# A change to a kernel

A Trainium2 kernel in raw Bass. Each change is traced through the code before it is run; then its result is given, and at the end why.

## The inputs

From the reference program:

~~~python
kernel_name = 'mk_conv_attn_hybrid_d2_conv_nchw256_r4_57004c'
~~~

The reference program's inputs, by name, type and shape:

~~~text
x: float32 [8, 64, 56, 56]
L0_conv_weight: float32 [64, 576]
L1_attn_Wq: float32 [64, 64]
L1_attn_bq: float32 [64]
L1_attn_Wk: float32 [64, 64]
L1_attn_bk: float32 [64]
L1_attn_Wv: float32 [64, 64]
L1_attn_bv: float32 [64]
L1_ffn_gate_w: float32 [64, 16]
L1_ffn_gate_b: float32 [16]
L1_ffn_w1: float32 [16, 64, 128]
L1_ffn_w2: float32 [16, 64, 128]
L1_ffn_w3: float32 [16, 128, 64]
~~~

## The kernel

This version passes the check below. Parts that the changes do not touch are left out, as marked.

~~~python
import concourse.bass as bass
from concourse import mybir
from contextlib import ExitStack
f32 = mybir.dt.float32
f32r = mybir.dt.float32r
i32 = mybir.dt.int32
u32 = mybir.dt.uint32
ALU = mybir.AluOpType
ACT = mybir.ActivationFunctionType
AX = mybir.AxisListType
BATCHES, CHANNELS, SIDE = 8, 64, 56
TOKENS = SIDE * SIDE
ROWS = 8
CHUNK = ROWS * SIDE
CHUNKS = TOKENS // CHUNK
ALL = BATCHES * CHUNKS
TILE = 112
PER = CHUNK // TILE
TILES = TOKENS // TILE
# ... lines 20 to 22 left out
EXPERTS, HIDDEN, TOP = 16, 128, 2
SLOTS = 128
SORTED_MOST = TOP * TOKENS // SLOTS + EXPERTS - 1
SLICE = -(-SORTED_MOST // CHUNKS)
PAIRS = SLICE // 2
SORTED_TILES = SLICE * CHUNKS
DIGIT = EXPERTS.bit_length() - 1
LAST_PAIRS = -(-(SORTED_MOST - SLICE * (CHUNKS - 1)) // 2)
ALL_PAIRS = PAIRS * (CHUNKS - 1) + LAST_PAIRS
FX_PARTS = ((0, 3), (3, PAIRS))
# ... lines 33 to 53 stand in the diff
GROUP = 4
Z_AFTER = 2
PROBS = 6
SHIFT = 26
# ... lines 58 to 63 stand in the diff
    def __call__(self, instruction, apart=False):
        instruction.then_inc(self.sem, 1)
        self.count += 1
        (wait_apart if apart else type(self.engine).wait_ge)(self.engine, self.sem, ONE + self.start + self.count)
class At:
    def __init__(self, u, c):
        self.u, self.c, self.static = u, c, isinstance(c, int)
        self.n = CHUNKS * u + c
        self.attends = 0 <= u < BATCHES
        self.ahead = self.attends and not (u == BATCHES - 1 and self.static and c == CHUNKS - 1)
# ... lines 74 to 113 stand in the diff
    sorted_x = [scratch(f"sorted_x{p}", (2 * ALL_PAIRS * SLOTS, 2 * CHANNELS)) for p in range(2)]
    sorted_y = [scratch(f"sorted_y{p}", (2 * ALL_PAIRS * SLOTS, CHANNELS)) for p in range(2)]
    kept = scratch("kept", (ALL, TILE, PER * CHANNELS))
    x_v = x.rearrange("b c h w -> b c (h w)")
    out_v = out.rearrange("b c h w -> b c (h w)")
    ctx = ExitStack()
    with ctx:
        def sb(name, shape, dt=f32):
            return ctx.enter_context(nc.sbuf_tensor(name, shape, dt))
# ... lines 123 to 126 left out
        before = sb("before", [TILE, TILE])
# ... lines 128 to 143 left out
        w12 = [sb(f"w12_{part}", [128, EXPERTS, 2 * HIDDEN], f32r) for part in ("hi", "lo")]
        w3s = sb("w3s", [HIDDEN, EXPERTS, CHANNELS])
# ... lines 146 to 151 left out
            sb(f"gn_{n}", [128, 1]) for n in ("mean", "d", "q", "e", "var", "rstd", "bias")]
# ... lines 153 to 174 left out
        xn2 = sb("xn2", [TILE, TILES, 2, CHANNELS], f32r)
# ... lines 176 to 182 left out
        gates = sb("gates", [TILE, 4, 2, TILES])
# ... lines 184 to 198 left out
        slot = sb("slot", [TILE, 4, TOP, TILES], u32)
        fx = sb("fx", [SLOTS, SLICE, 2, CHANNELS])
        fxT = sb("fxT", [128, 2 * SLOTS], f32r)
        th = sb("th", [SLOTS, 2, HIDDEN])
# ... lines 203 to 215 stand in the diff
        ps_m = [pb(f"ps_m{i}", [128, 512]) for i in range(2)]
        ps_o = pb("ps_o", [128, 512])
        ps_x = pb("ps_x", [128, 512])
# ... lines 219 to 221 left out
        names = """weights_in w12_in w_twice wt_done wt_ready aug_link aug_ready qk_prod_done qk_hi_ready qk_ready consts pool_chain
            w12_link w12_ready image_in w3_in x_st_in stats_done gn_link gn_mean_ready gn_mean_done gn_dev_ready gn_var_done
            gn_var_ready gn_rstd_ready gn_scale_ready xh_in xg_ready border_ready
            conv_done xconv_ready tt_done tok_ready ln_link ln_var ln_rstd xn_link xn_ready xt_done
            q_done q_ready k_ready
            qa_ready max_done max_red maxneg_ready shiftT_done shift_ready s_done p_ready pv_done
# ... lines 228 to 235 stand in the diff
        def cols(c):
            return bass.ds(c * CHUNK, CHUNK)
        def tiles(c):
            return bass.ds(c * PER, PER)
# ... lines 240 to 246 left out
        def _(sp):
            sp.wait_ge(started, 1)
# ... lines 249 to 260 left out
            for half in range(2):
                sp.dma_start(gate_s[64 * half:64 * half + 64, :], gate_w).then_inc(s["weights_in"], 16)
            def load_halo(b, c, count):
                wait_apart(sp, s["xconv_ready"], ONE + count)
                for half in range(2):
                    rows = halo(At(b - 1, c), half)
                    first = c * ROWS - 1 + half + rows.start
# ... lines 268 to 270 left out
                for half in range(2):
                    sp.dma_start(x_now[64 * half:64 * half + 64, :],
                                 x_v[b, :, bass.ds(c * CHUNK + half * (CHUNK // 2), CHUNK // 2)]).then_inc(s["xh_in"], 16)
            def load_slice(at, part):
                nxt = At(at.next_u, at.next_c) if at.static else None
                active, b, c, count = (at.active("experts"), at.batch("experts"), at.chunk("experts") + 1, PAIRS) \
                    if nxt is None else \
                    (nxt.active("experts"), nxt.batch("experts"), nxt.chunk("experts"), nxt.pair_count())
# ... lines 279 to 295 stand in the diff
                    wait_apart(sp, s["stats_done"], ONE + n)
# ... lines 297 to 307 stand in the diff
                    load_halo(0, 0, 0)
                if at.u == -1:
                    for pair in [at.c, at.c + 1] if at.static and at.c == CHUNKS - 1 else [at.c]:
                        wait_apart(sp, s["w12_ready"], ONE + pair)
                        for half in range(2):
                            for m, w in enumerate((w1, w2)):
                                sp.dma_start((th, up)[m][64 * half:64 * half + 64],
                                             w[bass.ds(pair * 2, 2)].rearrange("e c h -> c e h")).then_inc(s["w12_in"], 16)
                if at.active("post"):
                    r = at.index("post")
                    wait_apart(sp, s["o_used"], ONE + r + 1)
                    sp.dma_start(kept[bass.ds(r, 1)].rearrange("a p c -> (a p) c"),
                                 t_now[:].rearrange("p a c -> p (a c)")).then_inc(s["t_out_dma"], 16)
                if at.active("pre") and following is not None:
# ... lines 322 to 356 stand in the diff
            chain = Link(pool, s["pool_chain"], 0)
            chain(g.memset(ident[:], 0.0))
# ... lines 359 to 384 left out
            chain(g.memset(wk_a[:, 0, 0:1], 0.0))
            chain(g.memset(w_out[:], 0.0))
# ... lines 387 to 427 stand in the diff
            def norm2(at):
# ... lines 429 to 437 stand in the diff
            iterations(pool, body)
        @block.scalar
        def _(act):
            a = nc.scalar
            act.wait_ge(started, 1)
            def normed(at):
                n = at.index("pre")
                act.wait_ge(s["gn_scale_ready"], ONE + at.batch("pre") + 1)
# ... lines 446 to 455 left out
                a.activation(tok_held[:], tok[:, tiles(at.c), :], ACT.Copy).then_inc(s["held"], 1)
            def tokens(at):
                n = at.index("pre")
                if at.attends:
                    act.wait_ge(s["held"], ONE + at.n + 1)
# ... lines 461 to 464 left out
            def turned(at):
                n = at.index("pre")
                act.wait_ge(s["xt_done"], ONE + n + 1)
                a.activation(k_a[at.batch("pre") % 2][:, cols(at.c)], ps_y[:, 0:CHUNK], ACT.Copy).then_inc(s["k_ready"], 1)
            def turned2(at):
# ... lines 470 to 473 left out
            def gate_exp(at):
                r = at.index("post")
# ... lines 476 to 483 stand in the diff
            def expert(at, name, pair):
                f = at.pairs_before() + pair
                if name == "fx":
                    act.wait_ge(s["fx_t_done"], ONE + f + 1)
                    act.wait_ge(s["h_done"], ONE + f)
                    a.activation(fxT[:], ps_z[:, 0:2 * SLOTS], ACT.Copy).then_inc(s["fxT_ready"], 1)
# ... lines 490 to 496 stand in the diff
                    act.wait_ge(s["y_done"], ONE + f)
                    a.activation(hidT[:], (ps_z if at.attends else ps_m[0])[:, 0:2 * SLOTS], ACT.Copy).then_inc(s["ht_ready"], 1)
# ... lines 499 to 510 stand in the diff
                    .then_inc(s["qa_ready"], 1)
            def next_shift(n):
                wait_apart(act, s["shiftT_done"], ONE + n + 1)
# ... lines 514 to 519 stand in the diff
                        a.activation(prob[(at.n * TILES + i) % PROBS][:], ps_s[i % 2][0:TILE, 0:CHUNK], ACT.Exp).then_inc(s["p_ready"], 1)
                    if i == Z_AFTER and at.active("post"):
                        act.wait_ge(s["pv_done"], ONE + at.index("post") * TILES + TILES)
                        act.wait_ge(s["outp_done"], ONE + at.index("post"))
                        a.activation(z_s[:], ps_o[:, 0:CHUNK], ACT.Copy).then_inc(s["z_ready"], 1)
# ... lines 525 to 533 stand in the diff
                        next_shift(at.n + 1)
                if at.u == -1 and at.static and at.c == CHUNKS - 1:
                    next_queries(0)
                    next_shift(0)
            iterations(act, body)
        @block.vector
        def _(dve):
# ... lines 541 to 582 left out
            def stats(at):
# ... lines 584 to 624 left out
            def norm1(at):
                n = at.index("pre")
                dve.wait_ge(s["tok_ready"], ONE + n + 1)
                layer_norm(Link(dve, s["ln_link"], n * 5), tok[:, tiles(at.c), :], "ln_var", ln_c, ln_s)
# ... lines 629 to 639 left out
            def next_queries(n):
                dve.wait_ge(s["qa_ready"], ONE + n + 1)
                here = bass.ds(n % 2, 1)
# ... lines 643 to 654 left out
            def attended(at):
# ... lines 656 to 658 left out
                dve.wait_ge(s["held"], ONE + r + 1)
# ... lines 660 to 668 left out
            def norm2(at):
                r = at.index("post")
                dve.wait_ge(s["o_used"], ONE + r + 1)
# ... lines 672 to 679 stand in the diff
                link(v.tensor_tensor(ln2_c[:], ln2_c[:], ln2_s[:, 3, :].unsqueeze(2).to_broadcast([TILE, PER, CHANNELS]),
                                     ALU.mult))
                link(v.tensor_copy(hi, ln2_c[:]))
                v.tensor_tensor(lo, ln2_c[:], hi.bitcast(f32), ALU.subtract).then_inc(s["r_xn_ready"], 1)
            def gate(at):
                r, b, here = at.index("post"), at.batch("post"), tiles(at.chunk("post"))
                dve.wait_ge(s["logit_done"], ONE + r + 1)
                link = Link(dve, s["r_link"], r * 4)
                v.tensor_tensor(logit[:], ps_y[0:TILE, 0:PER * EXPERTS].rearrange("p (t e) -> p t e", e=EXPERTS),
                                gate_bb[:].unsqueeze(1).to_broadcast([TILE, PER, EXPERTS]), ALU.add)\
                    .then_inc(s["logit_used"], 1)
                wait_apart(dve, s["logit_used"], ONE + r + 1)
# ... lines 692 to 704 left out
            def gates_of(at):
                r, b, here = at.index("post"), at.batch("post"), tiles(at.chunk("post"))
# ... lines 707 to 725 left out
                v.tensor_tensor(flat3(upto), flat3(upto), ps_y[0:TILE, 0:EXPERTS * TILES], ALU.add).then_inc(s["rank_ready"], 1)
# ... lines 727 to 759 left out
            route_links = {}
            def expert(at, name, pair):
# ... lines 762 to 794 stand in the diff
                        reduces(at.n + 1, range(done, reach))
                        done = reach
# ... lines 797 to 805 stand in the diff
                        route_pick(b)
                    if routes and i in ROUTE:
                        ROUTE[i](b, link)
                    if i == NEXT_QUERIES and at.ahead:
                        next_queries(at.n + 1)
                    if i == MAX_TO and at.ahead:
                        max_total(at.n + 1)
                assert not routes or link.count == 25, link.count
                if at.u == -1 and at.static and at.c == CHUNKS - 1:
                    next_queries(0)
                    reduces(0, range(TILES))
                    max_total(0)
                    expert_weights(CHUNKS)
            iterations(dve, body)
        @block.tensor
        def _(pe):
# ... lines 822 to 869 left out
            def weigh(n, u, first):
                if first == 0:
                    pe.wait_ge(s["z_ready"], ONE + n)
                for i in range(first, first + GROUP):
                    pe.wait_ge(s["p_ready"], ONE + n * TILES + (i + 1))
# ... lines 875 to 877 left out
            class Bank:
                def __init__(self):
                    self.readers = []
                def take(self, *readers):
                    for name, count in self.readers:
# ... lines 883 to 888 stand in the diff
                pe.wait_ge(s["xg_ready"], ONE + n + 1)
                pe.wait_ge(s["border_ready"], ONE + edges(n))
# ... lines 891 to 898 left out
            def tokens(at):
                n = at.index("pre")
                bank_y.take(("tok_ready", n + 1))
                wait_apart(pe, s["xconv_ready"], ONE + n + 1)
# ... lines 903 to 905 left out
            def turned(at):
# ... lines 907 to 919 left out
            def attended(at):
# ... lines 921 to 927 left out
            def turned2(at):
# ... lines 929 to 934 left out
            def gate(at):
                r = at.index("post")
                bank_y.take(("logit_used", r + 1))
                for j in range(PER):
# ... lines 939 to 946 stand in the diff
                    last = t.transpose(ps_y[:, j * TILE:(j + 1) * TILE], t_out[:, j, :], ident[0:TILE, 0:TILE])
                last.then_inc(s["c_t_done"], 1)
            def mean(at):
# ... lines 950 to 967 left out
            picked = {}
            def expert(at, name, pair):
                f = at.pairs_before() + pair
                if name == "fx":
                    if pair == FX_PARTS[0][0]:
                        pe.wait_ge(s["fx_a_in"], ONE + (at.index("experts") + 1) * 16)
                    if pair == FX_PARTS[1][0]:
                        pe.wait_ge(s["fx_b_in"], ONE + (at.batch("experts") * (CHUNKS - 1) + at.chunk("experts") + 1) * 16)
                    if pair == 0:
                        pe.wait_ge(s["w3_in"], ONE + 16)
                        pe.wait_ge(s["experts_ready"], ONE + at.batch("experts") + 1)
# ... lines 979 to 982 left out
                    last.then_inc(s["fx_t_done"], 1)
                    for part, (first, last) in enumerate(FX_PARTS):
                        if pair == first:
                            code = pe.value_load(
# ... lines 987 to 1000 stand in the diff
                    (bank_z if at.attends else bank_turn).take(("ht_ready", f + 1))
                    pe.wait_ge(s["hid_ready"], ONE + f + 1)
# ... lines 1003 to 1005 left out
                    last.then_inc(s["ht_done"], 1)
                elif name == "down":
                    (bank_x if at.attends else bank_down).take(("fy_ready", f + 1))
# ... lines 1009 to 1032 stand in the diff
                    reach = max_reach(i)
                    if at.ahead:
                        maxima(at.n + 1, at.next_u, range(done, min(done + 1, reach)))
                    first = i - 1 - GROUP
                    if i % GROUP == 1 and first >= 0 and at.attends:
                        weigh(at.n, at.u, first)
                    if i == 1 and at.active("post"):
                        weigh(at.index("post"), at.batch("post"), TILES - GROUP)
                    if at.ahead:
                        maxima(at.n + 1, at.next_u, range(min(done + 1, reach), reach))
                        done = reach
                    if i == NEXT_QUERIES and at.ahead:
                        queries(at.n + 1, at.next_u, at.next_c)
# ... lines 1046 to 1054 stand in the diff
                    if routes and i == 15:
                        route_total(at.batch("post"))
                    if routes and i == 16:
                        route_rank(at.batch("post"))
                if at.u == -1 and at.static and at.c == CHUNKS - 1:
                    queries(0, 0, 0)
                    maxima(0, 0, range(TILES))
                    bank_y.take()
                    shift(0)
# ... lines 1064 to 1068 left out
def kernel(**inputs):
# ... lines 1070 to 1074 left out
    for name in INPUTS:
        a = np.ascontiguousarray(inputs[name])
        arrays[f"in_{name}"] = a
        args.append(nc.dram_tensor(f"in_{name}", a.shape, mybir.dt.from_np(a.dtype), kind="ExternalInput").ap())
    args.append(nc.dram_tensor("out_x", (BATCHES, CHANNELS, SIDE, SIDE), f32, kind="ExternalOutput").ap())
    build(nc, *args)
    return run_bass_kernel_spmd(nc, [arrays], core_ids=[0]).results[0]["out_x"]
~~~

## The check

Each version is built for the chip and then run in the instruction-level simulator with its race detector on. The run must end, and the outputs must be finite and agree with the reference within bounds. A version can fail by a data race, a semaphore race, a deadlock, NaN or inf, wrong values, a read of memory that it has not written, or a refusal by the build. The simulator fills memory that was never written with NaN and refuses most reads of bytes that still belong to an earlier tile.

## Change 1, to the kernel above

~~~diff
--- before.py
+++ after.py
@@ -33,21 +33,22 @@
 OCOLS = CHANNELS + 1
 GN_EPS, LN_EPS = 1e-5, 1e-5
 ONE = 1
-ZEROS = 2 * 16 * CHUNKS
+ROWS_MOVED = 16 * TOP * PER
 assert SLICE % 2 == 0 and TOKENS % CHUNK == 0 and 0 < LAST_PAIRS <= FX_PARTS[0][1]
-LAG = {"pre": -CHUNKS, "post": 1, "scatter": 1 + CHUNKS, "experts": 1 + 2 * CHUNKS, "combine": 1 + 3 * CHUNKS}
+LAG = {"pre": -CHUNKS, "post": 1, "experts": CHUNKS + 4}
+SCATTERS = ((0,), (1, 2, 3), (4, 5, 6), (), (), (), ())
+COMBINES = {4: (0, 1), 5: (2, 3), 6: (4, 5), 7: (6,)}
+COMBINE_AT, COMBINED_AT = (11, 19), (12, 21)
+LAST = ALL + 2 * CHUNKS
 STEPS = [(2, "pre", "normed"),
          (4, "post", "attended"), (4, "post", "residual"), (4, "post", "norm2"), (4, "pre", "conv"), (4, "pre", "convolved"),
          (6, "held", "hold"), (7, "pre", "tokens"), (7, "post", "apply2"), (8, "post", "turned2"), (8, "pre", "norm1"),
          (10, "post", "gate"), (11, "post", "picked"), (12, "post", "gate_exp"), (12, "pre", "apply1"),
-         (13, "post", "gates"), (14, "pre", "turned"), (19, "combine", "combine"), (21, "combine", "combined"), (21, "stats", "stats"),
+         (13, "post", "gates"), (14, "pre", "turned"), (21, "stats", "stats"),
          (22, "stats", "mean"), (23, "stats", "deviation"), (24, "stats", "variance"), (25, "stats", "scale")]
 EXPERT_STEPS = sorted(
     (at + 5 * g, order, name, g) for g in range(PAIRS) for at, order, name in
     ((1, 1, "fx"), (3, 3, "hidden"), (3, 4, "gated"), (5, 0, "turn"), (7, 2, "down")))
-EXPERT_STEPS_ALONE = sorted(
-    (at + 4 * g, order, name, g) for g in range(PAIRS) for at, order, name in
-    ((0, 0, "fx"), (3, 0, "hidden"), (3, 1, "gated"), (5, 0, "turn"), (8, 1, "down")))
 NEXT_QUERIES = 0
 KEYS = slice(1, CHANNELS)
 MAX_FROM, MAX_TO = 2, 25
@@ -58,6 +59,8 @@
 def wait_apart(engine, sem, value):
     engine.wait_ge(sem, value)
     engine.nop(nofuse=True)
+def moved(count, parity):
+    return (count + 1 - parity) // 2 * ROWS_MOVED
 class Link:
     def __init__(self, engine, sem, start):
         self.engine, self.sem, self.start, self.count = engine, sem, start, 0
@@ -74,40 +77,49 @@
         self.next_u = u + 1 if self.static and c == CHUNKS - 1 else u
         self.next_c = 0 if self.static and c == CHUNKS - 1 else c + 1
     def index(self, stage):
-        first = CHUNKS * self.u - LAG[stage] + (self.c if self.static else 1)
-        last = first if self.static else first + CHUNKS - 3
-        if last < 0:
-            return 0
-        if first >= ALL:
-            return ALL
-        return CHUNKS * self.u - LAG[stage] + self.c
+        return min(max(self.n - LAG[stage], 0), ALL)
     def active(self, stage):
         if stage == "held":
             return self.attends
         if stage == "stats":
             return 0 <= self.u + 2 < BATCHES
-        first = CHUNKS * self.u - LAG[stage] + (self.c if self.static else 1)
-        return 0 <= first < ALL
+        return 0 <= self.n - LAG[stage] < ALL
+    def scatters(self):
+        return [CHUNKS * (self.u - 1) + c for c in SCATTERS[self.c]] if 0 <= self.u - 1 < BATCHES else []
+    def combines(self):
+        image, place = (self.u - 3, 7) if self.c == 0 else (self.u - 2, self.c)
+        chunks = COMBINES[place] if place in COMBINES and 0 <= image < BATCHES else ()
+        return [(slot + len(COMBINE_AT) - len(chunks), CHUNKS * image + c) for slot, c in enumerate(chunks)]
+    def combined_before(self):
+        return sum(len(At(*divmod(n, CHUNKS)).combines()) for n in range(self.n))
     def batch(self, stage):
-        return (CHUNKS * self.u - LAG[stage] + (self.c if self.static else 1)) // CHUNKS
+        return (self.n - LAG[stage]) // CHUNKS
     def pair_count(self):
         return LAST_PAIRS if self.static and self.chunk("experts") == CHUNKS - 1 else PAIRS
     def pairs_before(self):
         index = self.index("experts")
-        if isinstance(index, int):
-            return index // CHUNKS * ALL_PAIRS + index % CHUNKS * PAIRS
-        return self.batch("experts") * ALL_PAIRS + self.chunk("experts") * PAIRS
+        return index // CHUNKS * ALL_PAIRS + index % CHUNKS * PAIRS
     def chunk(self, stage):
         return self.index(stage) - CHUNKS * self.batch(stage)
+def alone_pairs():
+    bodies = [At(*divmod(n, CHUNKS)) for n in range(ALL, ALL + LAG["experts"])]
+    return [(at, pair) for at in bodies for pair in range(at.pair_count())]
+def expert_steps(at):
+    if at.attends:
+        return [(i, name, at, pair) for i, _, name, pair in EXPERT_STEPS
+                if at.active("experts") and pair < at.pair_count()]
+    steps, pairs = [], alone_pairs()
+    here = [k for k, (mine, _) in enumerate(pairs) if mine.n == at.n]
+    if here and here[-1] == len(pairs) - 1:
+        here += [len(pairs) + k for k in range(3)]
+    for place, k in enumerate(here):
+        for name, behind in (("fx", 0), ("hidden", 1), ("gated", 1), ("down", 3), ("turn", 2)):
+            if 0 <= k - behind < len(pairs):
+                steps.append((1 + 4 * place, name) + pairs[k - behind])
+    return steps
 def iterations(engine, body):
-    for u in range(-2, BATCHES + 4):
-        if u == -2:
-            body(At(u, CHUNKS - 1))
-        elif u < BATCHES + 3:
-            for c in range(CHUNKS):
-                body(At(u, c))
-        else:
-            body(At(u, 0))
+    for n in range(-CHUNKS - 1, LAST + 1):
+        body(At(*divmod(n, CHUNKS)))
 def build(nc, x, conv_w, wq, bq, wk, bk, wv, bv, gate_w, gate_b, w1, w2, w3, out):
     def scratch(name, shape):
         return nc.dram_tensor(name, shape, f32, kind="Internal").ap()
@@ -203,13 +215,12 @@
         up = sb("up", [SLOTS, 2, HIDDEN])
         hid = sb("hid", [SLOTS, 2, HIDDEN])
         hidT = sb("hidT", [HIDDEN, 2 * SLOTS])
-        fy = sb("fy", [SLOTS, SLICE, CHANNELS])
+        fy = [sb(f"fy{p}", [SLOTS, SLICE, CHANNELS]) for p in range(2)]
         spare = (w3s[:].rearrange("p e c -> p (e c)"),
                  fx[:].rearrange("p t a c -> p (t a c)"))
         first_image = [at[:, half * CHUNK:(half + 1) * CHUNK] for at in spare for half in range(2)] + [z_s[:], xn2T[:], x_st[:]]
-        got1 = sb("got1", [TILE, PER, CHANNELS])
-        got2 = sb("got2", [TILE, PER, CHANNELS])
-        tc = sb("tc", [TILE, PER, CHANNELS])
+        got = [[sb(f"got{p}_{m}", [TILE, PER, CHANNELS]) for m in range(TOP)] for p in range(2)]
+        tc = [sb(f"tc{p}", [TILE, PER, CHANNELS]) for p in range(2)]
         t_out = sb("t_out", [TILE, PER, 128])
         out_s = sb("out_s", [CHANNELS, CHUNK])
         ps_s = [pb(f"ps_s{i}", [128, 512]) for i in range(2)]
@@ -228,8 +239,8 @@
             z_ready outp_done o_link o_used t_out_dma
             ln2_link r_var r_rstd xn2_link r_xn_ready r_t_done r_t_ready logit_done r_link gates_link logit_used gate_d_ready gate_e_ready
             gate_ready picks_ready total_done total_ready rank_done rank_ready rt_link slots_ready experts_ready
-            held scattered fx_a_in fx_b_in fx_t_done fxT_ready h_done th_ready f_link hid_ready ht_done
-            ht_ready y_done fy_ready fy_out gathered tc_in c_link c_ready c_t_done out_ready
+            held zeroed scattered0 scattered1 fx_a_in fx_b_in fx_t_done fxT_ready h_done th_ready f_link hid_ready ht_done
+            ht_ready y_done fy_ready fy_out gathered0 gathered1 tc_in0 tc_in1 c_link c_ready c_t_done out_ready
             stored""".split()
         s = {n: ctx.enter_context(nc.semaphore(n)) for n in names}
         block = ctx.enter_context(nc.Block())
@@ -279,17 +290,17 @@
                 first, last = FX_PARTS[part]
                 if active and first < count:
                     if part == 0:
-                        wait_apart(sp, s["scattered"], ZEROS + (b + 1) * (16 * TOP * TILES))
+                        for parity in range(2):
+                            wait_apart(sp, s[f"scattered{parity}"], moved((b + 1) * CHUNKS, parity))
                     if at.active("experts"):
                         wait_apart(sp, s["fx_t_done"], ONE + at.pairs_before() + min(last, at.pair_count()))
                     last = min(last, count)
                     sp.dma_start(fx[:, 2 * first:2 * last, :, :].rearrange("p t a c -> p t (a c)"),
                                  sorted_x[b % 2][bass.ds((c * SLICE + 2 * first) * SLOTS, 2 * (last - first) * SLOTS)]
                                  .rearrange("(t p) c -> p t c", p=SLOTS)).then_inc((s["fx_a_in"], s["fx_b_in"])[part], 16)
-            def store_out(at):
-                k = at.index("combine")
+            def store_out(k):
                 wait_apart(sp, s["out_ready"], ONE + k + 1)
-                sp.dma_start(out_v[at.batch("combine"), :, cols(at.chunk("combine"))], out_s[:]).then_inc(s["stored"], 16)
+                sp.dma_start(out_v[k // CHUNKS, :, cols(k % CHUNKS)], out_s[:]).then_inc(s["stored"], 16)
             def body(at, following=None):
                 if at.active("stats") and at.u > -2:
                     n = at.n + 2 * CHUNKS
@@ -297,11 +308,11 @@
                     for half in range(2):
                         sp.dma_start(x_st[64 * half:64 * half + 64, :], x_v[at.u + 2, :, cols(at.c)])\
                             .then_inc(s["x_st_in"], 16)
-                if at.active("combine"):
-                    k = at.index("combine")
-                    wait_apart(sp, s["c_ready"], ONE + k)
-                    sp.dma_start(tc[:].rearrange("p a c -> p (a c)"),
-                                 kept[bass.ds(k, 1)].rearrange("a p c -> (a p) c")).then_inc(s["tc_in"], 16)
+                for _, k in at.combines():
+                    if k >= 1:
+                        wait_apart(sp, s["c_ready"], ONE + k - 1)
+                    sp.dma_start(tc[k % 2][:].rearrange("p a c -> p (a c)"),
+                                 kept[bass.ds(k, 1)].rearrange("a p c -> (a p) c")).then_inc(s[f"tc_in{k % 2}"], 16)
                 if at.u == -2:
                     sp.wait_ge(s["stats_done"], ONE + CHUNKS)
                     sp.dma_start(w3s[:], w3.rearrange("e h c -> h e c")).then_inc(s["w3_in"], 16)
@@ -322,35 +333,26 @@
                     b, c = following
                     load_halo(b, c, at.index("pre") + 1)
                 load_slice(at, 0)
-                if at.active("combine") and at.attends:
-                    store_out(at)
                 load_slice(at, 1)
-                if at.active("combine") and not at.attends:
-                    store_out(at)
+                for _, k in at.combines():
+                    store_out(k)
                 if at.active("experts"):
                     many = 2 * at.pair_count()
                     wait_apart(sp, s["fy_ready"], ONE + at.pairs_before() + at.pair_count())
                     if at.batch("experts") >= 2:
-                        wait_apart(sp, s["gathered"], ZEROS + (at.batch("experts") - 1) * (16 * TOP * TILES))
+                        for parity in range(2):
+                            wait_apart(sp, s[f"gathered{parity}"], moved((at.batch("experts") - 1) * CHUNKS, parity))
                     sp.dma_start(sorted_y[at.batch("experts") % 2][bass.ds(at.chunk("experts") * (SLICE * SLOTS), many * SLOTS)]
-                                 .rearrange("(t p) c -> p t c", p=SLOTS), fy[:, 0:many, :]).then_inc(s["fy_out"], 16)
-            body(At(-2, CHUNKS - 1))
-            for u in range(-1, BATCHES + 4):
-                if u == BATCHES + 3:
-                    body(At(u, 0))
-                    break
-                body(At(u, 0), (u + 1, 1))
-                for c in range(1, CHUNKS - 2):
-                    body(At(u, c), (u + 1, c + 1))
-                five = At(u, CHUNKS - 2)
-                body(five, (u + 1, CHUNKS - 1))
-                body(At(u, CHUNKS - 1), (u + 2, 0) if u + 2 < BATCHES else None)
+                                 .rearrange("(t p) c -> p t c", p=SLOTS), fy[at.index("experts") % 2][:, 0:many, :]).then_inc(s["fy_out"], 16)
+            for n in range(-CHUNKS - 1, LAST + 1):
+                at, nxt = [At(*divmod(m, CHUNKS)) for m in (n, n + 1)]
+                body(at, (nxt.u + 1, nxt.c) if n >= -CHUNKS and nxt.u + 1 < BATCHES else None)
             sp.wait_ge(s["stored"], ONE + 16 * ALL)
         @block.gpsimd
         def _(pool):
             g = nc.gpsimd
             for n in names:
-                if n not in ("scattered", "gathered"):
+                if n not in ("zeroed", "scattered0", "scattered1", "gathered0", "gathered1"):
                     g.sem_inc(s[n], 1)
             g.sem_inc(started, 1)
             pool.wait_ge(started, 1)
@@ -387,41 +389,42 @@
             for half in range(2):
                 chain(g.memset(w_out[64 * half:64 * half + 1, CHANNELS:OCOLS], 1.0))
             chain(g.memset(t_out[:, :, CHANNELS:128], 0.0))
-            chain(g.memset(fy[:], 0.0))
+            chain(g.memset(fy[0][:], 0.0))
             g.memset(gn_q[:], 0.0).then_inc(s["consts"], 1)
             for p in range(2):
                 for c in range(CHUNKS):
                     many = min(SLICE, 2 * ALL_PAIRS - c * SLICE)
                     for half in range(2):
                         g.dma_start(sorted_x[p][c * SLICE * SLOTS:(c * SLICE + many) * SLOTS, half * CHANNELS:(half + 1) * CHANNELS]
-                                    .rearrange("(t p) c -> p t c", p=SLOTS), fy[:, 0:many, :])\
-                            .then_inc((s["scattered"], s["gathered"])[p], 16)
-            pool.wait_ge(s["scattered"], ZEROS + 0)
-            pool.wait_ge(s["gathered"], ZEROS + 0)
-            def scatter(at):
-                m, b = at.index("scatter"), at.batch("scatter")
+                                    .rearrange("(t p) c -> p t c", p=SLOTS), fy[0][:, 0:many, :])\
+                            .then_inc(s["zeroed"], 16)
+            pool.wait_ge(s["zeroed"], 4 * 16 * CHUNKS)
+            def scatter(m):
+                b, c = divmod(m, CHUNKS)
                 wait_apart(pool, s["slots_ready"], ONE + b + 1)
-                wait_apart(pool, s["scattered"], ZEROS + m * (16 * TOP * PER))
+                if m >= 2:
+                    wait_apart(pool, s[f"scattered{m % 2}"], m // 2 * ROWS_MOVED)
                 wait_apart(pool, s["r_xn_ready"], ONE + m + 1)
                 if b >= 2:
                     wait_apart(pool, s["fx_a_in"], ONE + (b - 1) * CHUNKS * 16)
                     wait_apart(pool, s["fx_b_in"], ONE + (b - 1) * (CHUNKS - 1) * 16)
-                for j in range(at.chunk("scatter") * PER, (at.chunk("scatter") + 1) * PER):
+                for j in range(c * PER, (c + 1) * PER):
                     for k in range(TOP):
                         g.indirect_dma_start(
                             out=sorted_x[b % 2], out_offset=bass.IndirectOffsetOnAxis(ap=slot[:, b % 4, k, j:j + 1], axis=0),
-                            in_=xn2[:, j, :, :].bitcast(f32).rearrange("p a c -> p (a c)"), in_offset=None).then_inc(s["scattered"], 16)
-            def gather(at):
-                k, b = at.index("combine"), at.batch("combine")
+                            in_=xn2[:, j, :, :].bitcast(f32).rearrange("p a c -> p (a c)"), in_offset=None).then_inc(s[f"scattered{m % 2}"], 16)
+            def gather(k):
+                b, c = divmod(k, CHUNKS)
                 wait_apart(pool, s["fy_out"], ONE + (b + 1) * CHUNKS * 16)
-                wait_apart(pool, s["c_ready"], ONE + k)
+                if k >= 1:
+                    wait_apart(pool, s["c_ready"], ONE + k - 1)
                 wait_apart(pool, s["slots_ready"], ONE + b + 1)
                 for j in range(PER):
-                    tile = at.chunk("combine") * PER + j
-                    for m, got in enumerate((got1, got2)):
+                    tile = c * PER + j
+                    for m in range(TOP):
                         g.indirect_dma_start(
-                            out=got[:, j, :], out_offset=None, in_=sorted_y[b % 2],
-                            in_offset=bass.IndirectOffsetOnAxis(ap=slot[:, b % 4, m, tile:tile + 1], axis=0)).then_inc(s["gathered"], 16)
+                            out=got[k % 2][m][:, j, :], out_offset=None, in_=sorted_y[b % 2],
+                            in_offset=bass.IndirectOffsetOnAxis(ap=slot[:, b % 4, m, tile:tile + 1], axis=0)).then_inc(s[f"gathered{k % 2}"], 16)
             def norm1(at):
                 wait_apart(pool, s["ln_var"], ONE + at.index("pre") + 1)
                 g.tensor_tensor(ln_s[:, 3, :], ln_s[:, 2, :], minus_half[0:TILE, :], ALU.pow).then_inc(s["ln_rstd"], 1)
@@ -429,9 +432,18 @@
                 wait_apart(pool, s["r_var"], ONE + at.index("post") + 1)
                 g.tensor_tensor(ln2_s[:, 3, :], ln2_s[:, 2, :], minus_half[0:TILE, :], ALU.pow).then_inc(s["r_rstd"], 1)
             def body(at):
-                for stage, name in (("scatter", scatter), ("post", norm2), ("pre", norm1), ("combine", gather)):
-                    if at.active(stage):
-                        name(at)
+                early = at.scatters() if at.c else []
+                early = early[:1] if at.attends else early
+                for m in early:
+                    scatter(m)
+                if at.active("post"):
+                    norm2(at)
+                if at.active("pre"):
+                    norm1(at)
+                for _, k in at.combines():
+                    gather(k)
+                for m in at.scatters()[len(early):]:
+                    scatter(m)
                 if at.active("stats") and at.static and at.c == CHUNKS - 1:
                     wait_apart(pool, s["gn_var_ready"], ONE + at.u + 3)
                     g.tensor_tensor(gn_rstd[:], gn_var[:], minus_half[:, 0:1], ALU.pow).then_inc(s["gn_rstd_ready"], 1)
@@ -476,8 +488,7 @@
                 act.wait_ge(s["gate_d_ready"], ONE + r + 1)
                 act.wait_ge(s["gate_ready"], ONE + r)
                 a.activation(gate_e[:], gate_d[:], ACT.Exp).then_inc(s["gate_e_ready"], 1)
-            def combined(at):
-                k = at.index("combine")
+            def combined(k):
                 act.wait_ge(s["c_t_done"], ONE + k + 1)
                 act.wait_ge(s["stored"], ONE + k * 16)
                 a.activation(out_s[:], ps_y[0:CHANNELS, 0:CHUNK], ACT.Copy).then_inc(s["out_ready"], 1)
@@ -490,7 +501,7 @@
                 elif name == "hidden":
                     act.wait_ge(s["h_done"], ONE + f + 1)
                     act.wait_ge(s["hid_ready"], ONE + f)
-                    a.activation(th[:], ps_x[:].rearrange("p (t m h) -> p t m h", t=2, m=2)[:, :, 0, :],
+                    a.activation(th[:], (ps_x if at.attends else ps_s[f % 2])[:].rearrange("p (t m h) -> p t m h", t=2, m=2)[:, :, 0, :],
                                  ACT.Tanh, scale=0.5).then_inc(s["th_ready"], 1)
                 elif name == "turn":
                     act.wait_ge(s["ht_done"], ONE + f + 1)
@@ -499,12 +510,12 @@
                 elif name == "down":
                     act.wait_ge(s["y_done"], ONE + f + 1)
                     if pair == 0:
-                        act.wait_ge(s["fy_out"], ONE + at.index("experts") * 16)
-                    a.activation(fy[:, 2 * pair:2 * pair + 2, :],
+                        act.wait_ge(s["fy_out"], ONE + max(at.index("experts") - 1, 0) * 16)
+                    a.activation(fy[at.index("experts") % 2][:, 2 * pair:2 * pair + 2, :],
                                  (ps_x if at.attends else ps_m[1])[:, 0:2 * CHANNELS].rearrange("p (t c) -> p t c", c=CHANNELS),
                                  ACT.Copy, scale=0.5).then_inc(s["fy_ready"], 1)
             events = {"normed": normed, "hold": hold, "tokens": tokens, "turned": turned,
-                      "turned2": turned2, "gate_exp": gate_exp, "combined": combined}
+                      "turned2": turned2, "gate_exp": gate_exp}
             def next_queries(n):
                 act.wait_ge(s["q_done"], ONE + n + 1)
                 a.activation(q_a[:, bass.ds(n % 2, 1), :].rearrange("p a c -> p (a c)"), ps_y[:, 0:CHUNK], ACT.Copy)\
@@ -514,6 +525,7 @@
                 a.activation(q_a[0:1, bass.ds(n % 2, 1), :].rearrange("p a c -> p (a c)"), ps_y[0:1, 0:CHUNK], ACT.Copy)\
                     .then_inc(s["shift_ready"], 1)
             def body(at):
+                experts = expert_steps(at)
                 for i in range(TILES):
                     if at.attends:
                         act.wait_ge(s["s_done"], ONE + at.n * TILES + (i + 1))
@@ -525,9 +537,12 @@
                     for step, stage, name in STEPS:
                         if step == i and name in events and at.active(stage):
                             events[name](at)
-                    for step, _, name, pair in (EXPERT_STEPS if at.attends else EXPERT_STEPS_ALONE):
-                        if step == i and at.active("experts") and pair < at.pair_count():
-                            expert(at, name, pair)
+                    for place, k in at.combines():
+                        if i == COMBINED_AT[place]:
+                            combined(k)
+                    for step, name, mine, pair in experts:
+                        if step == i:
+                            expert(mine, name, pair)
                     if i == NEXT_QUERIES and at.ahead:
                         next_queries(at.n + 1)
                     if i == SHIFT and at.ahead:
@@ -672,8 +687,8 @@
                 layer_norm(Link(dve, s["ln2_link"], r * 5), t_now[:], "r_var", ln2_c, ln2_s)
             def apply2(at):
                 r = at.index("post")
-                if at.active("scatter"):
-                    dve.wait_ge(s["scattered"], ZEROS + (at.index("scatter") + 1) * (16 * TOP * PER))
+                if r >= CHUNKS:
+                    dve.wait_ge(s[f"scattered{(r - CHUNKS) % 2}"], ((r - CHUNKS) // 2 + 1) * ROWS_MOVED)
                 dve.wait_ge(s["r_rstd"], ONE + r + 1)
                 link = Link(dve, s["xn2_link"], r * 2)
                 hi, lo = [xn2[:, tiles(at.chunk("post")), part, :] for part in range(2)]
@@ -762,33 +777,35 @@
                 f = at.pairs_before() + pair
                 if name == "gated":
                     dve.wait_ge(s["th_ready"], ONE + f + 1)
-                    both = ps_x[:].rearrange("p (t m h) -> p t m h", t=2, m=2)
+                    both = (ps_x if at.attends else ps_s[f % 2])[:].rearrange("p (t m h) -> p t m h", t=2, m=2)
                     v.scalar_tensor_tensor(out=up[:], in0=th[:], scalar=1.0, in1=both[:, :, 0, :],
                                            op0=ALU.add, op1=ALU.mult).then_inc(s["f_link"], 1)
                     dve.wait_ge(s["f_link"], ONE + f + 1)
                     dve.wait_ge(s["ht_done"], ONE + f)
                     v.tensor_tensor(hid[:], up[:], both[:, :, 1, :], ALU.mult).then_inc(s["hid_ready"], 1)
-            def combine(at):
-                k, b = at.index("combine"), at.batch("combine")
-                dve.wait_ge(s["gathered"], ZEROS + (k + 1) * (16 * TOP * PER))
-                dve.wait_ge(s["tc_in"], ONE + (k + 1) * 16)
+            def combine(k):
+                b, c = divmod(k, CHUNKS)
+                dve.wait_ge(s[f"gathered{k % 2}"], (k // 2 + 1) * ROWS_MOVED)
+                dve.wait_ge(s[f"tc_in{k % 2}"], ONE + (k // 2 + 1) * 16)
                 link = Link(dve, s["c_link"], k * 2)
-                for m, got in enumerate((got1, got2)):
-                    last = v.tensor_tensor(got[:], got[:], gates[:, b % 4, m, tiles(at.chunk("combine"))].unsqueeze(2)
+                first, second = got[k % 2]
+                for m in range(TOP):
+                    last = v.tensor_tensor(got[k % 2][m][:], got[k % 2][m][:], gates[:, b % 4, m, tiles(c)].unsqueeze(2)
                                            .to_broadcast([TILE, PER, CHANNELS]), ALU.mult)
                 link(last)
-                link(v.tensor_tensor(got1[:], got1[:], got2[:], ALU.add))
+                link(v.tensor_tensor(first[:], first[:], second[:], ALU.add))
                 dve.wait_ge(s["c_t_done"], ONE + k)
-                v.tensor_tensor(t_out[:, :, 0:CHANNELS], tc[:], got1[:], ALU.add).then_inc(s["c_ready"], 1)
+                v.tensor_tensor(t_out[:, :, 0:CHANNELS], tc[k % 2][:], first[:], ALU.add).then_inc(s["c_ready"], 1)
             events = {"normed": border, "convolved": conv, "norm1": norm1,
                       "apply1": apply1, "residual": attended, "norm2": norm2, "apply2": apply2, "picked": gate,
-                      "gates": gates_of, "combine": combine,
+                      "gates": gates_of,
                       "stats": stats, "deviation": last_of_image(deviation), "scale": last_of_image(scale)}
             def body(at):
                 routes = at.static and at.c == 0 and at.active("post")
                 b = at.batch("post")
                 done = 0
                 link = Link(dve, s["rt_link"], b * 25)
+                experts = expert_steps(at)
                 for i in range(TILES):
                     if at.ahead:
                         reach = max_reach(i)
@@ -797,9 +814,12 @@
                     for step, stage, name in STEPS:
                         if step == i and name in events and at.active(stage):
                             events[name](at)
-                    for step, _, name, pair in (EXPERT_STEPS if at.attends else EXPERT_STEPS_ALONE):
-                        if step == i and at.active("experts") and pair < at.pair_count():
-                            expert(at, name, pair)
+                    for place, k in at.combines():
+                        if i == COMBINE_AT[place]:
+                            combine(k)
+                    for step, name, mine, pair in experts:
+                        if step == i:
+                            expert(mine, name, pair)
                     if i == 3 and at.u == -1:
                         expert_weights(at.c)
                     if routes and i == 14:
@@ -883,6 +903,7 @@
                         wait_apart(pe, s[name], ONE + count)
                     self.readers = list(readers)
             bank_x, bank_y, bank_z, bank_turn, bank_down = Bank(), Bank(), Bank(), Bank(), Bank()
+            bank_h = [Bank(), Bank()]
             def conv(at):
                 n = at.index("pre")
                 bank_z.take(("xconv_ready", n + 1))
@@ -939,8 +960,7 @@
                     last = t.matmul(ps_y[0:TILE, j * EXPERTS:(j + 1) * EXPERTS], xn2T[:, j * TILE:(j + 1) * TILE],
                                     gate_s[:], start=True, stop=True)
                 last.then_inc(s["logit_done"], 1)
-            def combined(at):
-                k = at.index("combine")
+            def combined(k):
                 bank_y.take(("out_ready", k + 1))
                 wait_apart(pe, s["c_ready"], ONE + k + 1)
                 for j in range(PER):
@@ -987,14 +1007,14 @@
                                 codes[0:1, at.batch("experts") % 4, bass.ds(at.chunk("experts"), 1), part:part + 1]
                                 .rearrange("p a b -> p (a b)"), min_val=0, max_val=EXPERTS ** (2 * (last - first)) - 1)
                             for j in range(2 * (last - first)):
-                                picked[2 * first + j] = (code >> (j * DIGIT)) & (EXPERTS - 1)
+                                picked[2 * (f - pair + first) + j] = (code >> (j * DIGIT)) & (EXPERTS - 1)
                 elif name == "hidden":
-                    bank_x.take(("hid_ready", f + 1))
+                    (bank_x if at.attends else bank_h[f % 2]).take(("hid_ready", f + 1))
                     pe.wait_ge(s["fxT_ready"], ONE + f + 1)
                     for j in range(2):
                         for part in range(2):
-                            last = t.matmul(ps_x[:, j * 2 * HIDDEN:(j + 1) * 2 * HIDDEN], fxT[:, j * SLOTS:(j + 1) * SLOTS],
-                                            w12[part][:, bass.ds(picked[2 * pair + j], 1), :].rearrange("p a b -> p (a b)"),
+                            last = t.matmul((ps_x if at.attends else ps_s[f % 2])[:, j * 2 * HIDDEN:(j + 1) * 2 * HIDDEN], fxT[:, j * SLOTS:(j + 1) * SLOTS],
+                                            w12[part][:, bass.ds(picked[2 * f + j], 1), :].rearrange("p a b -> p (a b)"),
                                             start=(part == 0), stop=(part == 1))
                     last.then_inc(s["h_done"], 1)
                 elif name == "turn":
@@ -1009,24 +1029,29 @@
                     pe.wait_ge(s["ht_ready"], ONE + f + 1)
                     for j in range(2):
                         last = t.matmul((ps_x if at.attends else ps_m[1])[:, j * CHANNELS:(j + 1) * CHANNELS], hidT[:, j * SLOTS:(j + 1) * SLOTS],
-                                        w3s[:, bass.ds(picked[2 * pair + j], 1), :].rearrange("p a b -> p (a b)"),
+                                        w3s[:, bass.ds(picked[2 * f + j], 1), :].rearrange("p a b -> p (a b)"),
                                         start=True, stop=True)
                     last.then_inc(s["y_done"], 1)
             events = {"conv": conv, "tokens": tokens, "turned": turned,
-                      "attended": attended, "turned2": turned2, "gate": gate, "combined": combined, "mean": mean,
+                      "attended": attended, "turned2": turned2, "gate": gate, "mean": mean,
                       "variance": variance}
             def body(at):
-                pre, post, k = (at.index(n) for n in ("pre", "post", "combine"))
-                bank_x.readers = [("fy_ready", at.pairs_before())]
-                bank_z.readers = [("ht_ready", at.pairs_before()), ("xconv_ready", pre)]
-                bank_turn.readers = [("ht_ready", at.pairs_before()), ("max_red", ALL * TILES)]
-                bank_down.readers = [("fy_ready", at.pairs_before()), ("max_red", ALL * TILES)]
-                bank_y.readers = [] if at.attends and not (at.static and at.c == 0) else \
-                    [("k_ready", pre), ("logit_used", post), ("out_ready", k),
-                     ("rank_ready", min(max(at.u - (at.static and at.c == 0), 0), BATCHES)),
+                pre, post = (at.index(n) for n in ("pre", "post"))
+                if at.n <= ALL:
+                    bank_x.readers = [("fy_ready", at.pairs_before())]
+                    bank_z.readers = [("ht_ready", at.pairs_before()), ("xconv_ready", pre)]
+                if at.n == ALL:
+                    for bank in bank_h:
+                        bank.readers = [("p_ready", ALL * TILES)]
+                    for bank in (bank_turn, bank_down):
+                        bank.readers = [("max_red", ALL * TILES)]
+                bank_y.readers = [] if at.attends and at.c else \
+                    [("k_ready", pre), ("logit_used", post), ("out_ready", at.combined_before()),
+                     ("rank_ready", min(max(at.u - (at.c == 0), 0), BATCHES)),
                      ("gn_var_ready", min(max(at.u + 2, 0), BATCHES))]
                 routes = at.static and at.c == 0 and at.active("post")
                 done = 0
+                experts = expert_steps(at)
                 for i in range(TILES):
                     if at.attends:
                         scores(at, i)
@@ -1046,9 +1071,12 @@
                     for step, stage, name in STEPS:
                         if step == i and name in events and at.active(stage):
                             events[name](at)
-                    for step, _, name, pair in (EXPERT_STEPS if at.attends else EXPERT_STEPS_ALONE):
-                        if step == i and at.active("experts") and pair < at.pair_count():
-                            expert(at, name, pair)
+                    for place, k in at.combines():
+                        if i == COMBINED_AT[place]:
+                            combined(k)
+                    for step, name, mine, pair in experts:
+                        if step == i:
+                            expert(mine, name, pair)
                     if i == SHIFT and at.ahead:
                         bank_y.take()
                         shift(at.n + 1)
~~~

### Trace

1. The diff in order:
   - Constants: `ZEROS` goes; `ROWS_MOVED` is 16·2·4 = 128. `LAG["experts"]` is 11, and scatter and combine use per-body tables.
   - `At`, `moved`, `alone_pairs`, `expert_steps`: indices are plain integers, with a pipelined schedule after n = 56. Bodies run n = -8..70.
   - Buffers: `fy`, `got` and `tc` become two each (+5632 B per partition).
   - Semaphores: `scattered`, `gathered` and `tc_in` are split by parity; `zeroed` is new; `fy_out` stays single.
   - SP: parity waits, new `tc` loads, late `store_out`, `fy[index % 2]` stores.
   - Pool: zero fill from `fy[0]`, moved scatters and gathers.
   - ACT, DVE and PE: drain pairs use `ps_s[f % 2]`; ACT's `fy_out` wait is one chunk looser; `picked` is keyed by 2f + j; `bank_h` is new.

2. Numbers. `CHUNKS` = 7, `ALL` = 56, `SLICE` = 10, `PAIRS` = 5, `LAST_PAIRS` = 2, `ALL_PAIRS` = 32. Expert chunk e runs at n = e + 11, the last at n = 66. Image 7 combines at n = 67, 68, 69 and 70, so `LAST` = 70 covers all four places.

3. Do the zero fills add up? There are 2·7·2 = 28 DMAs of 16, giving 448, and the wait is 4·16·7 = 448. `zeroed` is not given the initial one, and its wait adds none. Closed.

4. Can scatters in flight confuse `scattered0/1`? `moved(7, 0)` = 4·128 and `moved(7, 1)` = 3·128, matching chunks 0,2,4,6 and 1,3,5. Scatter m waits `m // 2 * ROWS_MOVED` on its own parity: m = 2 waits 128, m = 3 waits 128, m = 55 waits 27·128. So no two groups of one parity overlap. `apply2` for r = 7 waits `scattered0` at 128, which is chunk 0. Closed.

5. Gathers: k waits `c_ready` at ONE + k - 1, so combine k-2 is done before set k % 2 is refilled. That combine waited for both `gathered` and `tc_in` of its parity. k = 2 waits two, k = 55 waits 55. The SP load uses the same bound. Closed by the parity split.

6. Reuse of DRAM halves: `sorted_y[b % 2]` is written after `moved((b - 1) * 7, parity)`, meaning images 0..b-2 are gathered. `sorted_x` waits for all loads of image b-2. Four-way `slot`, `gates` and `codes` are last used by n = 7b + 21, and slot b+4 starts at n = 7b + 29. Closed.

7. `fy_out`. The earlier ACT wait was index·16, so store e was issued only after store e-1 had finished. The new line is `act.wait_ge(s["fy_out"], ONE + max(at.index("experts") - 1, 0) * 16)`. For e = 0 and 1 it asks nothing; for e = 2 it asks ONE + 16; for e = 55 it asks ONE + 54·16.
   Is store 1 ordered after store 0 has landed? SP issues store 1 after `fy_ready` at ONE + 10. ACT reached that count without waiting on store 0. SP itself has no `fy_out` wait, and its `gathered` wait starts at image 2 and covers other stores.
   So the `fy_out` waits alone do not keep stores 0 and 1 from being in flight together on one semaphore. If nothing else orders store 0 first, chunk 2's wait for 17 may then be met by, for instance, 8 increments from each, while store 0 still reads `fy[0]`, which ACT is about to overwrite. The Trainium skill's DMA page describes exactly this: two DMAs in flight sharing one semaphore let a wait pass before the earlier has landed, and SDMA engines finish independently. Issue order on SP alone does not repair it.

8. Does another path order it in a middle trip? For e = 20, store 19 is issued after ACT's wait for ONE + 18·16, which covers stores 0..17. By the `fy_out` waits alone, store 18 may still be moving, and chunk 20's wait for ONE + 19·16 can take increments of store 19. The gather wait for (b+1)·112 only joins Pool at image ends and does not gate SP's next store. If no other path orders the stores, the race exists from chunk 2 onward, around n = 13.

9. Drain pipeline. Pairs k are numbered from n = 56: chunk 45 has k = 0..4, 46 has 5..9, 47 has 10..14, 48 has 15..16 (two pairs), and 49 begins at 17. Each place runs fx k, hidden k-1, gated k-1, down k-3, turn k-2.
   `fxT` is guarded by `h_done`, `hid` by `ht_done`, `hidT` by `y_done`, and `ps_s` by `bank_h` with `hid_ready` f+1. The first use waits `p_ready` at 56·28. The engines agree on this order.

10. Does SP keep up there? SP's body n = 58 ends by waiting for all of chunk 47: `pairs_before` = 217, plus 5, so the down for f = 221, k = 14. That down sits at k = 17's place, the first of n = 60, after `fx` of chunk 49. That `fx` waits `fx_a_in` at ONE + 50·16. Chunk 49's load is in SP body 59, behind the wait of body 58. SP waits for the down, PE waits for the load: a cycle. The short chunk 48 causes it; between full chunks the down comes early enough.

11. Remaining places: `picked[2 * f + j]` is written at keys 2(f - pair + first) + j, with f - pair constant over a chunk, so the keys agree. `fy[1]` is written in 0:many before its store. The new operands keep the earlier shapes and memories; Pool touches no PSUM.

12. Weighing. A fault and a suspicion stand. The drain cycle at n = 58 to 60 is certain, but lies far into the run. If no other path orders the stores, the unsplit `fy_out` lacks an ordering edge on every schedule from chunk 2, near n = 13, and a race detector that works from ordering meets it well before the drain. The forecast is a semaphore race on `fy_out`, with the deadlock the close alternative if the detector lets same-queue stores through.

Verdict before the run: it fails with a semaphore race (chance of passing: 3 in 100).

### Result

The version deadlocked.

~~~text
DeadlockException: Deadlock detected!
simulate(): machine quiescent with 6 timeline(s) still parked — deadlock:
  Core 0: ACT waits for PE, PE waits for SP, SP waits for ACT.
  Core 0: ACT is stuck at I-13403 (EventSemaphore, just before kernel.py:500): fx_t_done (Sem185) is 225 and must be >= 226. PE I-52988 (Matmult, kernel.py:1001) would add 1, but comes 3 instructions after I-52985, where PE is stuck; 31 more instructions would add to it.
  Core 0: PE is stuck at I-52985 (EventSemaphore, just before kernel.py:1001): fx_a_in (Sem183) is 785 and must be >= 801. SP I-1830 (DMACopy, kernel.py:298) would add 16, but comes 7 instructions after I-1818, where SP is stuck; 6 more instructions would add to it.
  Core 0: SP is stuck at I-1818 (EventSemaphore, just before kernel.py:345): fy_ready (Sem194) is 222 and must be >= 223. ACT I-13409 (Activation, kernel.py:514) would add 1, but comes 4 instructions after I-13403, where ACT is stuck; 34 more instructions would add to it.
  Core 0: DVE is stuck at I-23896 (TensorScalarPtr, kernel.py:781): th_ready (Sem188) is 224 and must be >= 225. ACT I-13407 (Activation, kernel.py:504) would add 1, but comes 3 instructions after I-13403, where ACT is stuck; 32 more instructions would add to it.
  Core 0: PL is stuck at I-5700 (EventSemaphore, just after kernel.py:413): fy_out (Sem195) is 753 and must be >= 785. SP I-1823 (DMACopy, kernel.py:345) would add 16, but comes 3 instructions after I-1818, where SP is stuck; 8 more instructions would add to it.
~~~

## Why change 1 failed

Another version passed the same check. Against the failing version (the hunks that bear on the fault; 2 others are left out):

~~~diff
--- before.py
+++ after.py
@@ -37,9 +37,10 @@
 assert SLICE % 2 == 0 and TOKENS % CHUNK == 0 and 0 < LAST_PAIRS <= FX_PARTS[0][1]
 LAG = {"pre": -CHUNKS, "post": 1, "experts": CHUNKS + 4}
 SCATTERS = ((0,), (1, 2, 3), (4, 5, 6), (), (), (), ())
-COMBINES = {4: (0, 1), 5: (2, 3), 6: (4, 5), 7: (6,)}
-COMBINE_AT, COMBINED_AT = (11, 19), (12, 21)
-LAST = ALL + 2 * CHUNKS
+COMBINES = {5: (0, 1), 6: (2, 3), 7: (4, 5), 8: (6,)}
+COMBINE_AT, COMBINED_AT = (11, 19, 22), (12, 21, 23)
+LATE = ALL + 5
+LAST = LATE + 2 * CHUNKS - 1
 STEPS = [(2, "pre", "normed"),
          (4, "post", "attended"), (4, "post", "residual"), (4, "post", "norm2"), (4, "pre", "conv"), (4, "pre", "convolved"),
          (6, "held", "hold"), (7, "pre", "tokens"), (7, "post", "apply2"), (8, "post", "turned2"), (8, "pre", "norm1"),
@@ -87,9 +88,16 @@
     def scatters(self):
         return [CHUNKS * (self.u - 1) + c for c in SCATTERS[self.c]] if 0 <= self.u - 1 < BATCHES else []
     def combines(self):
-        image, place = (self.u - 3, 7) if self.c == 0 else (self.u - 2, self.c)
-        chunks = COMBINES[place] if place in COMBINES and 0 <= image < BATCHES else ()
-        return [(slot + len(COMBINE_AT) - len(chunks), CHUNKS * image + c) for slot, c in enumerate(chunks)]
+        if self.n >= LATE:
+            return [(2, ALL - 2 * CHUNKS + self.n - LATE)]
+        image, place = (self.u - 3, self.c + CHUNKS) if self.c < 2 else (self.u - 2, self.c)
+        chunks = COMBINES[place] if place in COMBINES and 0 <= image < BATCHES - 2 else ()
+        return [(slot + 2 - len(chunks), CHUNKS * image + c) for slot, c in enumerate(chunks)]
+    def stores(self):
+        if self.attends:
+            return [self] if self.active("experts") else []
+        ends = self.n == ALL + LAG["experts"] - 1
+        return [At(*divmod(n, CHUNKS)) for n in range(self.n - 1, self.n + ends) if ALL <= n < ALL + LAG["experts"]]
     def combined_before(self):
         return sum(len(At(*divmod(n, CHUNKS)).combines()) for n in range(self.n))
     def batch(self, stage):
@@ -336,14 +344,14 @@
                 load_slice(at, 1)
                 for _, k in at.combines():
                     store_out(k)
-                if at.active("experts"):
-                    many = 2 * at.pair_count()
-                    wait_apart(sp, s["fy_ready"], ONE + at.pairs_before() + at.pair_count())
-                    if at.batch("experts") >= 2:
+                for mine in at.stores():
+                    e, b, many = mine.index("experts"), mine.batch("experts"), 2 * mine.pair_count()
+                    wait_apart(sp, s["fy_ready"], ONE + mine.pairs_before() + mine.pair_count())
+                    if b >= 2:
                         for parity in range(2):
-                            wait_apart(sp, s[f"gathered{parity}"], moved((at.batch("experts") - 1) * CHUNKS, parity))
-                    sp.dma_start(sorted_y[at.batch("experts") % 2][bass.ds(at.chunk("experts") * (SLICE * SLOTS), many * SLOTS)]
-                                 .rearrange("(t p) c -> p t c", p=SLOTS), fy[at.index("experts") % 2][:, 0:many, :]).then_inc(s["fy_out"], 16)
+                            wait_apart(sp, s[f"gathered{parity}"], moved((b - 1) * CHUNKS, parity))
+                    sp.dma_start(sorted_y[b % 2][bass.ds(mine.chunk("experts") * (SLICE * SLOTS), many * SLOTS)]
+                                 .rearrange("(t p) c -> p t c", p=SLOTS), fy[e % 2][:, 0:many, :]).then_inc(s[f"fy_out{e % 2}"], 16)
             for n in range(-CHUNKS - 1, LAST + 1):
                 at, nxt = [At(*divmod(m, CHUNKS)) for m in (n, n + 1)]
                 body(at, (nxt.u + 1, nxt.c) if n >= -CHUNKS and nxt.u + 1 < BATCHES else None)
@@ -510,7 +519,7 @@
                 elif name == "down":
                     act.wait_ge(s["y_done"], ONE + f + 1)
                     if pair == 0:
-                        act.wait_ge(s["fy_out"], ONE + max(at.index("experts") - 1, 0) * 16)
+                        act.wait_ge(s[f"fy_out{at.index('experts') % 2}"], ONE + at.index("experts") // 2 * 16)
                     a.activation(fy[at.index("experts") % 2][:, 2 * pair:2 * pair + 2, :],
                                  (ps_x if at.attends else ps_m[1])[:, 0:2 * CHANNELS].rearrange("p (t c) -> p t c", c=CHANNELS),
                                  ACT.Copy, scale=0.5).then_inc(s["fy_ready"], 1)
~~~

The message reports a ring of three queues made by the drain order. SP body 58 stores chunk 47. It waits for `ONE + at.pairs_before() + at.pair_count()` = 1 + 217 + 5 = 223; `fy_ready` is 222, so the down of f = 221 is missing. Drain pairs start at f = 207, so f = 221 is k = 14. `("down", 3)` places it at k = 17, which falls in chunk 49 because chunk 48 has only two pairs (k = 15, 16). At k = 17, `("fx", 0)` comes first: f = 224 of chunk 49, and PE waits for `fx_a_in` ≥ 1 + 50·16 = 801 with 785. SP issues that load in body 59, behind its own wait. ACT needs `fx_t_done` 226, which is that same `fx`. DVE and Pool are bystanders.

The repair's `stores()` puts chunk 47's store in SP body 59, after `load_slice`. Moving the last two images' combines to `LATE` = 61 keeps `store_out(42)` behind the store of chunk 48, which its gather needs. This cures the ring. The rule comes from the code: one queue runs in order, and the load sits behind a wait that depends on it. The Trainium skill lists unsatisfiable waits as a cause of hangs, so a chip would hang too (not run).

The trace in hindsight. Step 10 found the real cycle with the right numbers (217 + 5, f = 221, `ONE + 50·16`). Step 12 went wrong: it called the drain cycle "certain" and still ranked the `fy_out` suspicion above it, though another path ordering the stores had not been ruled out. No printed line shows that, and the run passed the trips near n = 13 without a report. Step 7's phrase that the wait "may then be met by" mixed increments goes by the `fy_out` waits alone, whereas step 10's cycle holds on every schedule; that difference stood in the printed code. Step 8 holds one smaller slip. It says that the gather wait for (b+1)·112 does not gate SP's next store, but in body n = 7b + 18 `store_out(7b)` waits for `out_ready`, which follows that gather, and it stands before the store of chunk 7b + 7, so all stores of image b have landed by then.

The shared `fy_out` still departs from the advice of the Trainium skill's DMA page (separate semaphores per in-flight buffer). The passing version does not have it: `fy_out{e % 2}`, with ACT waiting for `ONE + at.index('experts') // 2 * 16`, orders stores of one parity before reuse. The other numbers recounted, among them 5632 B and 27·128, are right.

To carry over. When a software pipeline delays a stage by a fixed number of pairs, test it across the shortest chunk: list which later load the delayed stage now stands behind, and whether the queue issuing that load first waits for the stage. A cycle found on every schedule outranks a suspected race for which another ordering path has not been ruled out.
